# A change to a kernel

A Trainium2 kernel in raw Bass. Each change is traced through the code before it is run; then its result is given, and at the end why.

## The inputs

From the reference program:

~~~python
kernel_name = 'mk_adaln_d2_jaxref_r8_912b45'
~~~

The reference program's inputs, by name, type and shape:

~~~text
L0_attn_x: float32 [2, 2048, 128]
L0_attn_Wq: float32 [128, 128]
L0_attn_Wk: float32 [128, 128]
L0_attn_Wv: float32 [128, 128]
L0_ffn_w_gate: float32 [352, 128]
L0_ffn_w_up: float32 [352, 128]
L0_ffn_w_down: float32 [128, 352]
L0_c: float32 [2, 128]
L0_wmod: float32 [128, 768]
L1_attn_qk: float32 [128, 128]
L1_attn_ov: float32 [128, 128]
L1_ffn_gate_w: float32 [8, 128]
L1_ffn_lb_bias: float32 [8]
L1_ffn_expert_gate_w: float32 [8, 64, 128]
L1_ffn_expert_up_w: float32 [8, 64, 128]
L1_ffn_expert_down_w: float32 [8, 128, 64]
L1_ffn_shared_gate_w: float32 [128, 128]
L1_ffn_shared_up_w: float32 [128, 128]
L1_ffn_shared_down_w: float32 [128, 128]
L1_c: float32 [2, 128]
L1_wmod: float32 [128, 768]
~~~

## The kernel

This version passes the check below. Parts that the changes do not touch are left out, as marked.

~~~python
from contextlib import ExitStack
import concourse.bass as bass
import numpy as np
from concourse import mybir
P = 128
BATCH, SEQ, D = 2, 2048, 128
TILES = SEQ // P
GROUP = 4
GROUPS = TILES // GROUP
BANK = 512
INNER = 352
BLOCK = 16
EXPERTS, EI, SI = 8, 64, 128
PAIRS = EXPERTS // 2
UNITS = PAIRS + 1
K_TILES = -(-INNER // P)
# ... lines 17 to 19 left out
ROUND = 1.5 * 2.0 ** 22
# ... lines 21 to 38 left out
    tiles = [(j, P) for j in range(i + 1)]
# ... lines 40 to 55 left out
def group_at(slot, first):
    g, off = divmod(slot - first, GROUP)
    return g if off == 0 and 0 <= g < GROUPS else None
def early_group(slot, first):
    g, off = divmod(slot - first, 2)
    return g if off == 0 and 1 <= g < GROUPS else None
def input_turns(batch, slot):
    firsts = (("fp4_first", FFN_LAG), ("fp4_rest", FFN_LAG + 1), ("norm2", DOWN_LAG + GROUP + 1), ("norm3", TILES + GROUP + 2))
    turns = [(kind, group_at(slot, first)) for kind, first in firsts if group_at(slot, first) is not None]
    if slot == NEXT_SLOT and batch + 1 < BATCH:
# ... lines 66 to 68 left out
MOE_W_BANK, MOE_W_LOW_SLOT = 3, 23
# ... lines 70 to 74 left out
SECOND_SLOT, WEIGHT_SLOT = ROUTE_SLOT + 2, ROUTE_SLOT + 3
SPLIT_SLOTS = {27: (0,), 28: (1,), 31: (2, 3)}
NORM3_AT, LOGITS_AT, WEIGHTS_AT, TOTALS_AT, SUMS_AT = 2, 3, 5, 7, 10
UNSEL_AT = {4: 1, 9: 2, 12: 3}
DOWN_BANK = 6
# ... lines 80 to 85 stand in the diff
def pair_used_by(m):
    return max((k for k in range(m) if moe_pair(k) == moe_pair(m)), default=None)
def moe_steps(units, lead):
    steps, done = [], 0
    for m in range(units):
        n = 0 if m < lead else 1 if m - done <= MOE_LAG else 2
        steps.append(list(range(done, done + n)))
        done += n
    return steps + [[n] for n in range(done, units)]
# ... lines 95 to 105 left out
def turn_order(batch):
    order = []
    for s in range(SLOTS):
        order += input_turns(batch, s)
        for c in range(len(turn_chunks(*divmod(s, TILES)))):
# ... lines 111 to 125 left out
def build(nc, x, cos, sin, wq, wk, wv, w_gate, w_up, w_down, c0, wmod0, qk, ov, gate_w, lb_bias,
          e_gate, e_up, e_down, s_gate, s_up, s_down, c1, wmod1, out):
    ctx = ExitStack()
    with ctx:
        def sb(name, shape, dt=F32):
            return ctx.enter_context(nc.sbuf_tensor(name, shape, dt))
        def sem(name):
            return ctx.enter_context(nc.semaphore(name))
        x_sb = sb("x_sb", [P, BATCH * TILES, P])
# ... lines 135 to 138 left out
        RAW_AT = {name: n for n, name in enumerate(RAW)}
        moe_raw = sb("moe_raw", [P, 3 * UNITS, P])
        EDGE_TILE = EDGE_FROM // GROUP * GROUP
# ... lines 142 to 160 left out
        COLUMNS = ((0, 0), (0, 1), (1, 0), (1, 1), (1, 3), (1, 4), (1, 5), (0, 2), (0, 5))
        GB1, GA0, GB0 = 6, 7, 8
        mod_col = sb("mod_col", [P, BATCH, len(COLUMNS)])
        ident = sb("ident", [P, P])
# ... lines 165 to 168 left out
        unpick = sb("unpick", [P, PAIRS, P], BF16)
# ... lines 170 to 217 left out
        unselT = rope_cos[:].bitcast(BF16)
        UNSEL_TILES = ALL // UNSEL_TURNS
# ... lines 220 to 225 left out
        moe_h = [t[:, k * BANK:(k + 1) * BANK] for t in moe_h_wide for k in range(4)] + [t[:] for t in (xq, qa, qp, xqT)]
        PRODUCTS = len(moe_h)
        LEAD = PRODUCTS - 1
        moe_s, moe_y = (probs[:, 0, n * 2 * BANK:(n + 1) * 2 * BANK].rearrange("p (k n) -> p k n", n=BANK)
                        for n in range(2))
        moe_s_at = [moe_s[:, 0, :], moe_s[:, 1, :], moe_y[:, 1, :]]
        moe_h_parts = [t[:].rearrange("p (k n) -> p k n", n=BANK) for t in h_parts]
# ... lines 233 to 240 left out
        DOWN_AT = 2 * UNITS * P
        SPLIT_AT_ONCE = DOWN_AT + P
        ps = ctx.enter_context(nc.psum_tensor("ps", [P, 8 * BANK], F32))
        def bank(n, a=0, b=BANK, rows=P):
            return ps[0:rows, n * BANK + a:n * BANK + b]
        TURN, OUT_AT, GATE, UP = 4, 5, 6, 7
        DOWN = slice(2 * P, 3 * P)
        SUMS = bank(7, 3 * P, 3 * P + 2 * EXPERTS)
# ... lines 249 to 259 left out
        out_stored = sem("out_stored")
# ... lines 261 to 287 left out
        var_ready = [sem(f"var_ready_{k}") for k in ("inner", "first")]
        rstd_ready = [sem(f"rstd_ready_{k}") for k in ("inner", "first")]
# ... lines 290 to 310 left out
        unselT_ready = sem("unselT_ready")
        unsel_zeroed = sem("unsel_zeroed")
        moe_w_turned = sem("moe_w_turned")
        moe_w_copied = sem("moe_w_copied")
        moe_w_ready = sem("moe_w_ready")
# ... lines 316 to 321 stand in the diff
        moe_product = sem("moe_product")
        moe_h_high = sem("moe_h_high")
        moe_in_high = sem("moe_in_high")
        moe_in_ready = sem("moe_in_ready")
        moe_down = sem("moe_down")
        moe_y_ready = sem("moe_y_ready")
        moe_turned = sem("moe_turned")
        out_ready = sem("out_ready")
        x_view = x.rearrange("b (t p) d -> p b t d", p=P)
        out_view = out.rearrange("b (t p) d -> p (b t) d", p=P)
# ... lines 332 to 342 left out
        def _(sp):
            for l, c in enumerate((c0, c1)):
                sp.dma_start(raw[2 * l:2 * l + 2, RAW_AT["c"], :], c).then_inc(c_loaded, 16)
            for l, w in enumerate((wmod0, wmod1)):
                sp.dma_start(wmod_sb[:, l, :], w).then_inc(c_loaded, 16)
            for name, w in (("wq", wq), ("wk", wk), ("wv", wv)):
                sp.dma_start(raw[:, RAW_AT[name], :], w).then_inc(attn_w_loaded, 16)
            sp.dma_start(raw[0:EXPERTS, RAW_AT["gate_w"], :], gate_w).then_inc(attn_w_loaded, 16)
            def load_x(b, t, n, loaded):
                sp.dma_start(x_sb[:, b * TILES + t:b * TILES + t + n, :], x_view[:, b, t:t + n]).then_inc(loaded, 16)
            def load_rope(a, z, loaded):
                sp.dma_start(rope_cos[:, a:z], cos[:, a:z]).then_inc(loaded, 16)
                sp.dma_start(rope_sin[:, a:z], sin[:, a:z]).then_inc(loaded, 16)
            load_x(0, 0, TILES // 2, x_first_loaded)
            whole = INNER // P
            for name, w in (("g", w_gate), ("u", w_up)):
                at = fp4_at[name]
                sp.dma_start(fp4_raw[:, at:at + whole * P].rearrange("p (k h) -> p k h", h=P),
                             w[0:whole * P, :].rearrange("(k p) h -> p k h", p=P)).then_inc(fp4_w_loaded, 16)
                sp.dma_start(fp4_raw[0:INNER - whole * P, at + whole * P:at + (whole + 1) * P],
                             w[whole * P:, :]).then_inc(fp4_w_loaded, 16)
            sp.dma_start(fp4_raw[:, fp4_at["d"]:], w_down).then_inc(fp4_w_loaded, 16)
            load_rope(0, BANK, rope_first_loaded)
            load_x(0, TILES // 2, TILES // 2, x_loaded)
            sp.dma_start(qk_sb[:], qk).then_inc(layer1_w_loaded, 16)
            sp.dma_start(ov_raw[:], ov).then_inc(layer1_w_loaded, 16)
            sp.dma_start(lb_row[:], lb_bias.partition_broadcast(P)).then_inc(layer1_w_loaded, 16)
            load_rope(BANK, SEQ, rope_loaded)
            load_x(1, 0, TILES, x_loaded)
            sp.wait_ge(edge_zeroed, 1)
            for b in range(BATCH):
                for g in range(EDGE_TILE // GROUP, GROUPS):
                    sp.wait_ge(v_ready, b * 2 * GROUPS + g + 1)
                    if b and g == EDGE_TILE // GROUP:
                        sp.wait_ge(x_attn, (b - 1) * SLOTS + TILES)
                    done = b * (GROUPS - EDGE_TILE // GROUP) + g - EDGE_TILE // GROUP
                    if done:
                        sp.wait_ge(v_edge_loaded, 16 * done)
                    tiles = slice(g * GROUP - EDGE_TILE, (g + 1) * GROUP - EDGE_TILE)
                    sp.dma_start(v_edge[P - 1:P, tiles, :], v_sb[0:1, g * GROUP:(g + 1) * GROUP, :]).then_inc(v_edge_loaded, 16)
            EDGES = BATCH * (GROUPS - EDGE_TILE // GROUP)
            sp.wait_ge(v_edge_loaded, 16 * EDGES)
            sp.wait_ge(x_attn, (BATCH - 1) * SLOTS + TILES)
            for n, (shared, pairs) in enumerate(((s_gate, e_gate), (s_up, e_up), (s_down, e_down))):
                at = n * UNITS
                sp.dma_start(moe_raw[:, at, :], shared).then_inc(moe_w_loaded, 16)
                if n < 2:
                    sp.dma_start(moe_raw[:, at + 1:at + UNITS, :],
                                 pairs.rearrange("(q a) i h -> (a i) q h", a=2)).then_inc(moe_w_loaded, 16)
                else:
                    sp.dma_start(moe_raw[:, at + 1:at + UNITS, :].rearrange("h q (a i) -> h (q a) i", a=2),
# ... lines 394 to 403 stand in the diff
            for name in ("g", "u"):
                at = fp4_at[name] + (K_TILES - 1) * P
                pool.wait_ge(zeroed, 1 + (name == "u"))
                pool.memset(fp4_raw[K_SIZE[-1]:P, at:at + P], 0.0).then_inc(zeroed, 1)
            pool.wait_ge(zeroed, 3)
# ... lines 409 to 413 left out
            pool.memset(unpick[:], 0.0).then_inc(zeroed, 1)
# ... lines 415 to 417 left out
            pool.affine_select(out=ident[:], in_=ident[:], compare_op=ALU.not_equal, fill=1.0, base=0,
# ... lines 419 to 423 left out
            uv = unpick[:].rearrange("p q (a i) -> p q a i", a=2)
# ... lines 425 to 427 left out
            pool.tensor_copy(ident_b[:], ident[:]).then_inc(consts, 1)
# ... lines 429 to 431 left out
            def scale_and_shift(kinds, n):
                rows = slice(0, kinds)
# ... lines 434 to 436 left out
                pool.tensor_scalar(minus_mean[:, rows, :], mv[:, rows, :, 0], -1.0, None, ALU.mult)
                pool.tensor_tensor(rstd[:, rows, :], veps[:, rows, :], half[:, rows, :], ALU.pow).then_inc(rstd_ready[0], 1)
                pool.wait_ge(rstd_ready[0], n)
                pool.tensor_tensor(shift[:, rows, :], minus_mean[:, rows, :], rstd[:, rows, :],
                                   ALU.mult).then_inc(shift_ready, 1)
# ... lines 442 to 445 left out
            pool.tensor_tensor(fp4_q, fp4_q, fp4_abs, ALU.add).then_inc(fp4_rounded, 1)
            pool.wait_ge(fp4_rounded, 1)
            pool.tensor_tensor(fp4_q, fp4_q, fp4_abs, ALU.subtract).then_inc(fp4_rounded, 1)
            pool.wait_ge(fp4_rounded, 2)
            pool.tensor_tensor(blocks(fp4_q), blocks(fp4_q), fp4_wide(1), ALU.mult).then_inc(fp4_rounded, 1)
            for b in range(BATCH):
                def modulate_1(g):
                    tiles = [xn[:, g, t * P:(t + 1) * P] for t in range(GROUP)]
                    first = b * TILES + g * GROUP
                    def add_shift(t):
                        pool.wait_ge(h_scaled, first + t + 1)
                        pool.tensor_tensor(tiles[t], tiles[t], mod_row_now[:, 0, :], ALU.add).then_inc(h_shifted, 1)
                    for t in range(GROUP):
                        pool.wait_ge(xn1_ready, first + t + 1)
                        pool.tensor_tensor(tiles[t], tiles[t], mod_row_now[:, 1, :], ALU.mult).then_inc(h_scaled, 1)
# ... lines 461 to 463 left out
                def hq_scaled(n):
# ... lines 465 to 467 left out
                    pool.tensor_tensor(hq[:, n % 2, :], ha[:], hp[:], ALU.add).then_inc(hq_step, 1)
                    pool.wait_ge(hq_step, b * 2 * TILES + 2 * n + 1)
                    pool.tensor_tensor(hq[:, n % 2, :], hq[:, n % 2, :], hp[:], ALU.subtract).then_inc(hq_step, 1)
                    pool.wait_ge(hq_step, b * 2 * TILES + 2 * n + 2)
                    blocks = hq[:, n % 2, :].rearrange("p (k e) -> p k e", e=BLOCK)
                    pool.tensor_tensor(blocks, blocks, qh[:, 2, :].unsqueeze(2).to_broadcast(
                        [P, INNER // BLOCK, BLOCK]), ALU.mult).then_inc(hq_ready, 1)
                def xq_scaled(g):
# ... lines 476 to 478 left out
                    for part, (a, z) in enumerate(FP4_PARTS):
                        cols, done = slice(a * P, z * P), b * 4 * GROUPS + 4 * g + 2 * part
                        pool.tensor_tensor(xq[:, cols], qa[:, cols], qp[:, cols], ALU.add).then_inc(xq_step, 1)
# ... lines 482 to 492 left out
                def rope_low(g, which):
                    high, low = (t[:, g * BANK:(g + 1) * BANK] for t in (k_parts, q_parts)[which])
                    pool.wait_ge(rope_high, b * ROPE_SUMS + 2 * (g - 1) + which + 1)
                    pool.tensor_tensor(low, rope_t[:, 2 * which, :], high.bitcast(F32), ALU.subtract).then_inc(q_ready, 1)
                def keys_low(g):
                    cols = slice(g * BANK, (g + 1) * BANK)
# ... lines 499 to 501 left out
                def q1_low(g):
                    cols = slice(g * BANK, (g + 1) * BANK)
# ... lines 504 to 511 left out
                def moe_w_low(k):
                    cols = slice(k * BANK, min((k + 1) * BANK, SPLIT_AT_ONCE))
# ... lines 514 to 516 left out
                for s in range(SLOTS):
                    at = lambda first: group_at(s, first)
# ... lines 519 to 551 left out
        def _(pe):
# ... lines 553 to 557 left out
            for n, (l, chunk) in enumerate(COLUMNS):
                mm = pe.matmul(bank(3, 2 * n, 2 * n + 2), wmod_sb[:, l, chunk * P:(chunk + 1) * P],
# ... lines 560 to 564 left out
            for b in range(BATCH):
                mm = pe.matmul(bank(2, b * P, (b + 1) * P), silu_cb[:, 2 + b, :], wmod_sb[:, 1, 2 * P:3 * P],
                               start=True, stop=True)
            mm.then_inc(setup_pe, 1)
            def turn_normed(g, dst=TURN):
                for t in range(GROUP):
                    mm = pe.transpose(bank(dst, t * P, (t + 1) * P), xn[:, g, t * P:(t + 1) * P], ident[:])
# ... lines 572 to 579 left out
            for n, group in enumerate(SETUP_T):
# ... lines 581 to 598 left out
                for k, src in enumerate(group):
                    mm = pe.transpose(bank(TURN + n % GROUP, k * P, k * P + src.shape[0], src.shape[1]), src,
# ... lines 601 to 603 left out
            def score_products(s, c):
# ... lines 605 to 607 left out
                last = c == len(score_chunks(layer, i)) - 1
# ... lines 609 to 640 left out
            for b in range(BATCH):
# ... lines 642 to 645 left out
                def turn_group(key):
                    kind, g = key
                    if kind in ("fp4_first", "fp4_rest"):
# ... lines 649 to 651 left out
                        for t in range(*FP4_PARTS[part]):
                            mm = pe.transpose(bank(TURN, t * P, (t + 1) * P), xq[:, t * P:(t + 1) * P], ident[:])
# ... lines 654 to 688 left out
                def scores(s, c):
# ... lines 690 to 692 left out
                    done = min(c, len(score_chunks(*divmod(s - 1, TILES))) - 1)
# ... lines 694 to 701 left out
                def turn_probs(s, c):
                    layer, i = divmod(s, TILES)
                    first, chunk = c * BANK, turn_chunks(layer, i)[c]
                    last = first + sum(size for _, size in chunk)
# ... lines 706 to 708 left out
                    for k, (j, size) in enumerate(chunk):
                        mm = pe.transpose(bank(TURN, k * P, (k + 1) * P, size),
# ... lines 711 to 717 left out
                def values(s, c):
# ... lines 719 to 725 left out
                    for k, (j, size) in enumerate(chunks[c]):
                        n = TURNS_BEFORE[layer, i] + c
                        mm = pe.matmul(bank(OUT_AT, 0, V_W), probsT[0:size, n % 4, k * P:(k + 1) * P],
# ... lines 729 to 753 left out
                def turn_hq(n):
                    pe.wait_ge(hq_ready, b * TILES + n + 1)
                    bank_free(("hq", n))
                    for k, size in enumerate(K_SIZE):
                        mm = pe.transpose(bank(TURN, k * P, (k + 1) * P, size),
                                          hq[:, n % 2, k * P:k * P + size], ident[:])
                    mm.then_inc(turned, 1)
                def down(n):
                    out_of_bank(("hq", n))
                    outputs_read(n + DOWN_LAG)
                    for k, size in enumerate(K_SIZE):
                        mm = pe.matmul(bank(OUT_AT, DOWN.start, DOWN.stop), hqT[0:size, k * P:(k + 1) * P],
# ... lines 766 to 782 left out
                def logits(g):
# ... lines 784 to 790 left out
                    for t in range(GROUP):
                        at = b * SEQ + (g * GROUP + t) * P
                        mm = pe.matmul(bank(UP, t * EXPERTS, (t + 1) * EXPERTS), hT_all[:, at:at + P],
                                       router_T[:], start=True, stop=True)
                    mm.then_inc(logits_ready, 1)
                def turn_moe_w(s, k):
# ... lines 797 to 799 left out
                    for n in range(k * GROUP, min((k + 1) * GROUP, 3 * UNITS)):
                        mm = pe.transpose(bank(MOE_W_BANK, n % GROUP * P, (n % GROUP + 1) * P), moe_raw[:, n, :], ident[:])
                    mm.then_inc(moe_w_turned, 1)
                def turn_unsel(k):
# ... lines 804 to 807 left out
                    for n in range(UNSEL_TILES):
                        half_tile = bank(GATE, n * EI, (n + 1) * EI).bitcast(BF16)
                        mm = pe.transpose(half_tile, unsel[:, k * UNSEL_TILES + n, :], ident_b[:])
                    mm.then_inc(unsel_turned, 1)
                for s in range(SLOTS):
                    following = len(score_chunks(*divmod(s + 1, TILES))) if s + 1 < SLOTS else 0
                    n = len(turn_chunks(*divmod(s, TILES)))
# ... lines 815 to 848 left out
            def moe_gate_up(m):
                g, u = divmod(m, UNITS)
                pair = 2 * moe_pair(m)
                if pair_used_by(m) is not None:
                    pe.wait_ge(moe_product, pair_used_by(m) + 1)
                if pair == TURN and m < 3:
                    pe.wait_ge(x_attn, BATCH * SLOTS)
                if u == 0:
                    pe.wait_ge(moe_in_ready, g + 1)
# ... lines 858 to 867 stand in the diff
                pe.matmul(dst, weights[0], high, start=start, stop=False)
# ... lines 869 to 888 stand in the diff
                    pe.wait_ge(totals_ready, 2)
                    pe.matmul(SUMS, ones[:], totals[:, 0, :], start=True, stop=False)
                    pe.matmul(SUMS, ones[:], totals[:, 1, :], start=False, stop=True).then_inc(sums_ready, 1)
                if m < MOE_ALL:
                    moe_gate_up(m)
# ... lines 894 to 900 left out
                    turn_unsel(UNSEL_AT[m])
                for n in outs:
                    if n == 0:
                        pe.wait_ge(unselT_ready, UNSEL_TURNS)
                        pe.wait_ge(mean_ready, 1)
# ... lines 906 to 912 stand in the diff
            act.activation(silu_c[:], bank(TURN, 0, 2 * BATCH), ACT.Silu).then_inc(setup_act, 1)
            def turned_group(n):
                act.wait_ge(setup_pe, n + 4)
                return bank(TURN + n % GROUP)
            src = turned_group(0)
            for n, (plain, rot) in enumerate(((wqT, wqrT), (wkT, wkrT))):
                cols = src[:, n * P:(n + 1) * P]
                act.activation(plain[:], cols, ACT.Copy)
                from_pairs, to_pairs = (t.rearrange("p (i two) -> p i two", two=2) for t in (cols, rot[:]))
                act.activation(to_pairs[:, :, 0], from_pairs[:, :, 1], ACT.Copy, scale=-1.0)
                act.activation(to_pairs[:, :, 1], from_pairs[:, :, 0], ACT.Copy)
            act.activation(router_T[:], src[:, 2 * P:2 * P + EXPERTS], ACT.Copy).then_inc(setup_act, 1)
            act.activation(wv_g[:].rearrange("p b n -> p (b n)"), turned_group(1)[:, 0:BATCH * P],
                           ACT.Copy).then_inc(setup_act, 1)
            act.wait_ge(turned, 1)
            act.activation(hT[:, 0:BANK], bank(TURN), ACT.Identity, scale=mod_col[:, 0, 1:2],
                           bias=mod_col[:, 0, 0:1]).then_inc(copied, 1)
            act.wait_ge(fp4_rounded, 3)
            for b in range(BATCH):
                act.activation(fp4_d[:, b, :], fp4_q[:, fp4_at["d"]:], ACT.Copy,
                               scale=mod_col[:, b, GB0:GB0 + 1]).then_inc(fp4_gated, 1)
            for n in range(2):
                act.activation(w_guT[:, n * INNER:(n + 1) * INNER], turned_group(2 + n)[:, 0:INNER],
                               ACT.Copy).then_inc(setup_act, 1)
            for b in range(BATCH):
                src = turned_group(4 + b).rearrange("p (k n) -> p k n", n=P)
                act.activation(w_dg[:, b, 0:K_TILES - 1, :], src[:, 0:K_TILES - 1, :], ACT.Copy)
                act.activation(w_dg[0:K_SIZE[-1], b, K_TILES - 1, :], src[0:K_SIZE[-1], K_TILES - 1, :],
                               ACT.Copy).then_inc(setup_act, 1)
            def put_v_at(g, n, src=UP):
# ... lines 943 to 945 left out
                act.activation(v_sb[:, g * GROUP:(g + 1) * GROUP, 0:P],
                               bank(src).rearrange("p (t d) -> p t d", d=P), ACT.Copy).then_inc(v_ready, 1)
# ... lines 948 to 954 left out
            for b in range(BATCH):
                def filled(key):
                    act.wait_ge(turned, TURN_AT[b, *key] + 1)
                def copy_group(key, src=TURN):
                    kind, g = key
                    filled(key)
                    if kind in ("fp4_first", "fp4_rest"):
                        a, z = FP4_PARTS[kind == "fp4_rest"]
                        act.activation(xqT[:, a * P:z * P], bank(TURN, a * P, z * P), ACT.Copy).then_inc(copied, 1)
                        return
                    scale = {"norm0": 1, "next": 1, "norm2": 3, "norm3": 5}[kind]
                    mod = mod_next if kind == "next" else mod_now
                    args = dict(scale=mod[:, scale:scale + 1], bias=mod[:, scale - 1:scale])
                    cols = slice(g * BANK, (g + 1) * BANK)
                    if kind == "norm2":
                        act.activation(h_parts[0][:, cols], bank(TURN), ACT.Identity, **args)
                    if kind != "norm3":
                        act.activation(hT[:, cols], bank(TURN), ACT.Identity, **args).then_inc(copied, 1)
# ... lines 973 to 975 left out
                def normalise(kind, t, g):
                    return act.activation(xn[:, g, t * P:(t + 1) * P], x_sb[:, b * TILES + g * GROUP + t, :], ACT.Identity,
                                          scale=rstd[:, kind, t:t + 1], bias=shift[:, kind, t:t + 1])
# ... lines 979 to 991 left out
                def put_projected(s):
# ... lines 993 to 995 left out
                    if g is not None:
# ... lines 997 to 999 left out
                        act.activation(q_parts[0][:, g * BANK:(g + 1) * BANK], projected, ACT.Copy,
                                       scale=float(D) ** -0.5).then_inc(q_high, 1)
                    if v is not None:
                        put_v(v, GROUPS + v, SPARE_V if in_spare_banks(s) else UP)
                def exp(s, c):
                    start, width = score_chunks(*divmod(s, TILES))[c]
                    if c == 0:
                        act.wait_ge(max_ready, b * SLOTS + s + 1)
                        if s >= 2:
                            last = len(turn_chunks(*divmod(s - 2, TILES))) - 1
# ... lines 1010 to 1038 left out
                def router_score(tiles, function, scale):
                    act.activation(rt[0][:, tiles, :], logits_sb[:, tiles, :], function, scale=scale).then_inc(sigm_ready, 1)
                def copy_moe_w(k):
                    act.wait_ge(moe_w_turned, k + 1)
                    cols = slice(k * BANK, min((k + 1) * BANK, 3 * UNITS * P))
# ... lines 1044 to 1046 left out
                    act.activation(moe_w_full[:, cols], bank(MOE_W_BANK, 0, cols.stop - cols.start), ACT.Copy).then_inc(moe_w_copied, 1)
                def copy_unsel(k):
                    act.wait_ge(unsel_turned, k + 1)
                    act.activation(unselT[:, 2 * k * BANK:2 * (k + 1) * BANK], bank(GATE).bitcast(BF16),
                                   ACT.Copy).then_inc(unselT_ready, 1)
                def round_rope(g, which):
                    act.wait_ge(rope_summed, b * ROPE_SUMS + 2 * (g - 1) + which + 1)
                    act.activation((k_parts, q_parts)[which][0][:, g * BANK:(g + 1) * BANK], rope_t[:, 2 * which, :],
                                   ACT.Copy).then_inc(rope_high, 1)
                act.activation(mod_now[:], mod_col[:, bass.ds(b, 1), :].rearrange("p a n -> p (a n)"), ACT.Copy)
                act.activation(mod_next[:], mod_col[:, bass.ds(BATCH - 1 - b, 1), :].rearrange("p a n -> p (a n)"),
                               ACT.Copy).then_inc(setup_act, 1)
# ... lines 1059 to 1064 left out
                for s in range(SLOTS):
                    n = len(score_chunks(*divmod(s, TILES)))
                    turns = len(turn_chunks(*divmod(s, TILES)))
# ... lines 1068 to 1071 left out
                    if b + 1 == BATCH and s == ROUTE_SLOT:
                        act.wait_ge(logits_sum, EARLY // GROUP)
                        router_score(slice(0, EARLY), ACT.Exp, -1.0)
# ... lines 1075 to 1096 left out
                    if b + 1 == BATCH and s == SLOTS - 1:
                        copy_unsel(0)
                if b + 1 < BATCH:
                    put_v_at(0, (b + 1) * 2 * GROUPS)
                    copy_group(("norm3", GROUPS - 1))
# ... lines 1102 to 1122 stand in the diff
                if m == NORM3_AT:
                    copy_group(("norm3", GROUPS - 1), GATE)
                if m == LOGITS_AT:
                    act.wait_ge(logits_sum, BATCH * GROUPS)
                    router_score(slice(EARLY, ALL), ACT.Sigmoid, 1.0)
                if m in UNSEL_AT:
                    copy_unsel(UNSEL_AT[m])
                for n in outs_at(m + SPLIT_AHEAD):
                    high_part(n)
# ... lines 1132 to 1139 stand in the diff
            def link(ins):
                steps[0] += 1
                ins.then_inc(dve_step, 1)
                dve.wait_ge(dve_step, steps[0])
            dve.wait_ge(setup_act, 1)
            dve.wait_ge(zeroed, 10)
            for n in range(2 * BATCH):
                last = dve.tensor_scalar(silu_cb[:, n, :], ones[:], silu_c[:, n:n + 1], None, ALU.mult)
            last.then_inc(setup_dve, 1)
            def at_least_quarter(dst, src, shape):
                w = src.shape[-1] * src.shape[-2]
                up, low = (t[:, 0:w].rearrange(shape, b=BATCH) for t in (up_t, low_t))
                link(dve.tensor_scalar(up, src, 0.25, None, ALU.max))
                link(dve.tensor_scalar(low, src, -0.25, None, ALU.min))
                link(dve.scalar_tensor_tensor(out=up, in0=src, scalar=0.0, in1=up, op0=ALU.is_ge, op1=ALU.mult))
                link(dve.scalar_tensor_tensor(out=low, in0=src, scalar=0.0, in1=low, op0=ALU.is_lt, op1=ALU.mult))
                link(dve.tensor_tensor(dst, up, low, ALU.add))
            def send_statistics(kind, kinds, link):
# ... lines 1158 to 1161 left out
                rows = slice(kind, kind + kinds)
                dve.tensor_scalar(veps[:, rows, :], mv[:, rows, :, 1], LN_EPS, None, ALU.add).then_inc(var_ready[kind // 2], 1)
            def first_tile(batch, t):
                return x_sb[:, bass.ds(batch * TILES + t, 1), :].rearrange("p t d -> p (t d)")
            def first_statistics(batch, g, link):
                for t in range(GROUP):
                    ins = dve.bn_stats(bn[:, 2, t, :], first_tile(batch, g * GROUP + t))
                link(ins)
                send_statistics(2, 1, link)
            def first_normalise(b, batch, g):
                dve.wait_ge(rstd_ready[1], (b + 1) * GROUPS + g + 1)
                for t in range(GROUP):
                    ins = dve.tensor_scalar(xn[:, g, t * P:(t + 1) * P], first_tile(batch, g * GROUP + t), mv[:, 2, t, 0:1],
                                            rstd[:, 2, t:t + 1], ALU.subtract, ALU.mult)
                ins.then_inc(xn0_ready, 1)
            def first_rotate(b, which, link):
                high, low = (t[:, 0:BANK] for t in (k_parts, q_parts)[which])
                total = rope_t[:, 2 * which, :]
                for n in range(2):
                    dve.wait_ge(proj_ready, (b + 1) * 5 * GROUPS + 2 * which + n + 1)
                    dve.tensor_tensor(rope_t[:, 2 * which + n, :], bank((GATE, UP)[n]),
                                      (rope_cos, rope_sin)[n][:, 0:BANK], ALU.mult).then_inc(roped, 1)
# ... lines 1184 to 1186 left out
                dve.tensor_tensor(low, total, high.bitcast(F32), ALU.subtract).then_inc(q_ready, 1)
# ... lines 1188 to 1190 left out
            cols = bank(3, 0, 2 * len(COLUMNS)).rearrange("p (n b) -> p b n", b=BATCH)
# ... lines 1192 to 1196 left out
            for b in range(BATCH):
                last = dve.tensor_scalar(wv_s[:, b, :], raw[:, RAW_AT["wv"], :], mod_col[:, b, GA0:GA0 + 1], None,
                                         ALU.mult)
            last.then_inc(setup_dve, 1)
# ... lines 1201 to 1210 left out
            dve.tensor_scalar(fp4_abs, fp4_abs, 1.0, ROUND, ALU.max, ALU.mult).then_inc(fp4_scaled, 1)
# ... lines 1212 to 1236 left out
            scores, key, first, second, rest, weight = rt
# ... lines 1238 to 1274 left out
            def mean_weights():
# ... lines 1276 to 1279 left out
                for a in range(2):
                    rows = slice(a * EI, (a + 1) * EI)
                    last = dve.tensor_tensor(mean_c[rows, :], by_half(SUMS[:, 0:EXPERTS])[rows, :, a],
# ... lines 1283 to 1291 left out
            def split_input(g):
                src = hT_all[:, g * BANK:(g + 1) * BANK]
                high, low = (moe_in[g % GROUPS][:, part, :] for part in range(2))
# ... lines 1295 to 1299 left out
            for b in range(BATCH):
# ... lines 1301 to 1310 left out
                def normalise_in_slot(s):
                    at = lambda first: group_at(s, first + 1)
# ... lines 1313 to 1317 left out
                def rotate(g, which, banks):
                    cols = slice(g * BANK, (g + 1) * BANK)
# ... lines 1320 to 1370 left out
                def quantise(a, m, src, n_blocks, scales, last_wait):
# ... lines 1372 to 1382 left out
                    last = dve.tensor_scalar(m, m, 1.0, ROUND, ALU.max, ALU.mult)
# ... lines 1384 to 1390 left out
                def combine(n):
# ... lines 1392 to 1394 left out
                    dve.scalar_tensor_tensor(out=silu_g[:, n % 2, :], in0=silu_g[:, n % 2, :], scalar=0.5,
                                             in1=bank(UP, 0, INNER), op0=ALU.mult, op1=ALU.mult).then_inc(gu_used, 1)
# ... lines 1397 to 1402 left out
                def add_down(n):
                    dve.wait_ge(down_ready, b * TILES + n + 1)
                    dve.tensor_tensor(x_tile(n), x_tile(n), bank(OUT_AT, DOWN.start, DOWN.stop),
                                      ALU.add).then_inc(x_ffn, 1)
                    dve.wait_ge(x_ffn, b * TILES + n + 1)
                def take_logits(g):
                    dve.wait_ge(logits_ready, b * GROUPS + g + 1)
                    dve.tensor_tensor(logits_sb[:, bass.ds(b * TILES + g * GROUP, GROUP), :], bank(UP, 0, GROUP * EXPERTS).rearrange(
                        "p (t e) -> p t e", e=EXPERTS), lb_row[:].unsqueeze(1).to_broadcast([P, GROUP, EXPERTS]),
                                      ALU.add).then_inc(logits_sum, 1)
                link(dve.tensor_copy(mod_row_now[:], mod_row[:, bass.ds(b, 1), :, :].rearrange("p a k n -> p (a k) n")))
                def route_in(s):
                    if s == ROUTE_SLOT:
                        first_choice(slice(0, EARLY), 1)
                    if s == SECOND_SLOT:
                        second_choice(slice(0, EARLY))
                    if s == WEIGHT_SLOT:
                        choice_weights(slice(0, EARLY))
                        add_totals(slice(0, EARLY), 0)
                    if s == UNSEL_WRITE_SLOT:
                        dve.wait_ge(unsel_zeroed, 1)
                        write_unsel(slice(0, EARLY))
                    for g in SPLIT_SLOTS.get(s, ()):
                        split_input(g)
                for s in range(SLOTS):
                    following = len(score_chunks(*divmod(s + 1, TILES))) if s + 1 < SLOTS else 0
# ... lines 1429 to 1454 left out
                    if group_at(s, LOGIT_SLOT) is not None:
                        take_logits(group_at(s, LOGIT_SLOT))
                if b + 1 < BATCH:
                    normalise_in_slot(SLOTS + 1)
                    first_maximum(b)
# ... lines 1460 to 1477 stand in the diff
                    product(m)
                if m == 0:
                    normalise_in_slot(SLOTS + 1)
                if m == NORM3_AT:
                    take_logits(GROUPS - 1)
# ... lines 1483 to 1494 left out
                g, u = divmod(m, UNITS)
                if u == 1 and GROUPS <= g + 1 < BATCH * GROUPS:
                    split_input(g + 1)
                for n in outs_at(m + SPLIT_AHEAD):
                    low_part(n)
# ... lines 1500 to 1506 stand in the diff
        "L1_ffn_shared_down_w", "L1_c", "L1_wmod"]
def rope_tables():
    i = np.arange(D // 2, dtype=np.float32)
    theta = np.float32(10000.0) ** (np.float32(-2.0) * i / np.float32(D))
    angle = np.arange(SEQ, dtype=np.float32)[:, None] * theta[None, :]
    scale = np.float32(D ** -0.25)
    return [np.ascontiguousarray(np.repeat(f(angle) * scale, 2, axis=1).T.astype(np.float32)) for f in (np.cos, np.sin)]
# ... lines 1514 to 1530 left out
~~~

## The check

Each version is built for the chip and then run in the instruction-level simulator with its race detector on. The run must end, and the outputs must be finite and agree with the reference within bounds. A version can fail by a data race, a semaphore race, a deadlock, NaN or inf, wrong values, a read of memory that it has not written, or a refusal by the build. The simulator fills memory that was never written with NaN and refuses most reads of bytes that still belong to an earlier tile.

## Change 1, to the kernel above

~~~diff
--- before.py
+++ after.py
@@ -80,6 +80,17 @@
 SPLIT_AHEAD, ADD_Y_AFTER = 2, 1
 MOE_DEPTH, MOE_LAG = 4, 3
 TURN_Y_UNIT = 3
+LAST_UNIT = BATCH * GROUPS * UNITS - 1
+def moe_pieces(n):
+    pieces = 2 if n == LAST_UNIT else 1
+    return [(k, slice(k * BANK // pieces, (k + 1) * BANK // pieces)) for k in range(pieces)]
+LAST_GROUP = BATCH * GROUPS
+def out_group(n):
+    return LAST_GROUP if n == LAST_UNIT else n // UNITS
+def out_end(g):
+    return max(n for n in range(LAST_UNIT + 1) if out_group(n) == g)
+def out_pieces(g):
+    return moe_pieces(out_end(g))
 THREE_PAIRS = 15
 def moe_pair(m):
     return m % 3 if m < THREE_PAIRS else m % 2
@@ -316,6 +327,7 @@
         sums_ready = sem("sums_ready")
         mean_ready = sem("mean_ready")
         totals_ready = sem("totals_ready")
+        moe_gate_ready = sem("moe_gate_ready")
         moe_gu_ready = sem("moe_gu_ready")
         moe_silu = sem("moe_silu")
         moe_h_ready = sem("moe_h_ready")
@@ -394,10 +406,15 @@
                                  pairs.rearrange("e h i -> h e i")).then_inc(moe_w_loaded, 16)
             for b in range(BATCH):
                 for g in range(GROUPS):
-                    sp.wait_ge(out_ready, b * GROUPS + g + 1)
-                    sp.dma_start(out_view[:, bass.ds(b * TILES + g * GROUP, GROUP), :],
-                                 x_sb[:, bass.ds(b * TILES + g * GROUP, GROUP), :]).then_inc(out_stored, 16)
-            sp.wait_ge(out_stored, 16 * BATCH * GROUPS)
+                    done = b * GROUPS + g
+                    if done == LAST_GROUP - 1:
+                        done = LAST_GROUP
+                    for k, cols in out_pieces(done):
+                        sp.wait_ge(out_ready, done + 1 + k)
+                        first = b * TILES + g * GROUP + cols.start // P
+                        tiles = slice(first, first + (cols.stop - cols.start) // P)
+                        sp.dma_start(out_view[:, tiles, :], x_sb[:, tiles, :]).then_inc(out_stored, 16)
+            sp.wait_ge(out_stored, 16 * (LAST_GROUP - 1 + len(out_pieces(LAST_GROUP))))
         @block.gpsimd
         def _(pool):
             pool.memset(ident[:], 0.0).then_inc(zeroed, 1)
@@ -858,10 +875,11 @@
                 if u == 1 and g % 2 == 0:
                     pe.wait_ge(unselT_ready, g // 2 + 1)
                 high, low = (moe_in[g % GROUPS][:, part, :] for part in range(2))
-                three_passes(bank(pair), u * P, high, low, True, u == 0)
+                mm = three_passes(bank(pair), u * P, high, low, True, u == 0)
                 if u:
-                    pe.matmul(bank(pair), unpick[:, u - 1, :], unselT[:, g * BANK:(g + 1) * BANK],
-                              start=False, stop=True)
+                    mm = pe.matmul(bank(pair), unpick[:, u - 1, :], unselT[:, g * BANK:(g + 1) * BANK],
+                                   start=False, stop=True)
+                mm.then_inc(moe_gate_ready, 1)
                 three_passes(bank(pair + 1), (UNITS + u) * P, high, low, True, True).then_inc(moe_gu_ready, 1)
             def three_passes(dst, at, high, low, start, stop):
                 weights = [w[:, at:at + P] for w in moe_w]
@@ -869,20 +887,25 @@
                 pe.matmul(dst, weights[0], low, start=False, stop=False)
                 return pe.matmul(dst, weights[1], high, start=False, stop=stop)
             def moe_out(n):
-                g, u = divmod(n, UNITS)
-                pe.wait_ge(moe_h_ready, n + 1)
-                if u == 0 and g >= 2:
+                g, u = out_group(n), n % UNITS
+                first, last = n == 0 or out_group(n - 1) != g, n == out_end(g)
+                if first and g >= 2:
                     pe.wait_ge(moe_y_ready, g - 1)
-                high, low = (t[:, n % MOE_DEPTH, :] for t in moe_h_parts)
-                three_passes(bank(DOWN_BANK + g % 2), DOWN_AT + u * P, high, low, u == 0, u == UNITS - 1).then_inc(moe_down, 1)
+                for k, cols in moe_pieces(n):
+                    pe.wait_ge(moe_h_ready, n + 1 + k)
+                    high, low = (t[:, n % MOE_DEPTH, cols] for t in moe_h_parts)
+                    three_passes(bank(DOWN_BANK + g % 2)[:, cols], DOWN_AT + u * P, high, low, first,
+                                 last).then_inc(moe_down, 1)
             def turn_y(g):
-                pe.wait_ge(moe_y_ready, g + 1)
                 pe.wait_ge(moe_product, THREE_PAIRS)
                 if g >= 2:
                     pe.wait_ge(out_ready, g - 1)
-                for t in range(GROUP):
-                    mm = pe.transpose(bank(TURN + g % 2, t * P, (t + 1) * P), moe_y[:, g % 2, t * P:(t + 1) * P], ident[:])
-                mm.then_inc(moe_turned, 1)
+                for k, cols in out_pieces(g):
+                    pe.wait_ge(moe_y_ready, g + 1 + k)
+                    for t in range(cols.start // P, cols.stop // P):
+                        mm = pe.transpose(bank(TURN + g % 2, t * P, (t + 1) * P), moe_y[:, g % 2, t * P:(t + 1) * P],
+                                          ident[:])
+                    mm.then_inc(moe_turned, 1)
             pe.wait_ge(moe_w_ready, 3)
             for m, outs in enumerate(plan):
                 if m == SUMS_AT:
@@ -906,7 +929,8 @@
                     moe_out(n)
                     if n % UNITS == TURN_Y_UNIT and n >= UNITS:
                         turn_y(n // UNITS - 1)
-            turn_y(BATCH * GROUPS - 1)
+            turn_y(LAST_GROUP - 1)
+            turn_y(LAST_GROUP)
         @block.scalar
         def _(act):
             act.wait_ge(setup_pe, 1)
@@ -1102,21 +1126,25 @@
                     first_exp(b)
                     act.wait_ge(copied, TURN_AT[b, "norm3", GROUPS - 1] + 1)
             def silu(m):
-                act.wait_ge(moe_gu_ready, m + 1)
+                act.wait_ge(moe_gate_ready, m + 1)
                 if pair_used_by(m) is not None:
                     act.wait_ge(moe_product, pair_used_by(m) + 1)
                 act.activation(moe_s_at[moe_pair(m)], bank(2 * moe_pair(m)), ACT.Silu).then_inc(moe_silu, 1)
             def high_part(n):
-                act.wait_ge(moe_product, n + 1)
                 if n >= MOE_DEPTH:
                     act.wait_ge(moe_down, n - MOE_DEPTH + 1)
-                act.activation(moe_h_parts[0][:, n % MOE_DEPTH, :], moe_h[n % PRODUCTS], ACT.Copy).then_inc(moe_h_high, 1)
+                for k, cols in moe_pieces(n):
+                    act.wait_ge(moe_product, n + 1 + k)
+                    act.activation(moe_h_parts[0][:, n % MOE_DEPTH, cols], moe_h[n % PRODUCTS][:, cols],
+                                   ACT.Copy).then_inc(moe_h_high, 1)
             def put_y(g):
-                act.wait_ge(moe_down, (g + 1) * UNITS)
                 if g >= 2:
                     act.wait_ge(moe_turned, g - 1)
-                act.activation(moe_y[:, g % 2, :], bank(DOWN_BANK + g % 2), ACT.Copy,
-                               scale=mod_col[:, g // GROUPS, GB1:GB1 + 1]).then_inc(moe_y_ready, 1)
+                for k, cols in out_pieces(g):
+                    act.wait_ge(moe_down, out_end(g) + 1 + k)
+                    batch = min(g // GROUPS, BATCH - 1)
+                    act.activation(moe_y[:, g % 2, cols], bank(DOWN_BANK + g % 2)[:, cols], ACT.Copy,
+                                   scale=mod_col[:, batch, GB1:GB1 + 1]).then_inc(moe_y_ready, 1)
             act.activation(tick_silu[:], ones[:, 0:1], ACT.Silu)
             silu(0)
             for m in range(len(plan) + SPLIT_AHEAD):
@@ -1132,8 +1160,8 @@
                 if m + 1 < MOE_ALL:
                     silu(m + 1)
                 for n in outs_at(m):
-                    if n % UNITS == UNITS - 1:
-                        put_y(n // UNITS)
+                    if n == out_end(out_group(n)):
+                        put_y(out_group(n))
         @block.vector
         def _(dve):
             steps = [0]
@@ -1460,18 +1488,26 @@
                     take_logits(GROUPS - 1)
             def product(m):
                 dve.wait_ge(moe_silu, m + 1)
+                dve.wait_ge(moe_gu_ready, m + 1)
                 if m >= PRODUCTS:
                     dve.wait_ge(moe_h_ready, m - PRODUCTS + 1)
-                dve.tensor_tensor(moe_h[m % PRODUCTS], moe_s_at[moe_pair(m)], bank(2 * moe_pair(m) + 1),
-                                  ALU.mult).then_inc(moe_product, 1)
+                for _, cols in moe_pieces(m):
+                    dve.tensor_tensor(moe_h[m % PRODUCTS][:, cols], moe_s_at[moe_pair(m)][:, cols],
+                                      bank(2 * moe_pair(m) + 1)[:, cols], ALU.mult).then_inc(moe_product, 1)
             def low_part(n):
-                high, low = (t[:, n % MOE_DEPTH, :] for t in moe_h_parts)
-                dve.wait_ge(moe_h_high, n + 1)
-                dve.tensor_tensor(low, moe_h[n % PRODUCTS], high.bitcast(F32), ALU.subtract).then_inc(moe_h_ready, 1)
+                for k, cols in moe_pieces(n):
+                    high, low = (t[:, n % MOE_DEPTH, cols] for t in moe_h_parts)
+                    dve.wait_ge(moe_h_high, n + 1 + k)
+                    dve.tensor_tensor(low, moe_h[n % PRODUCTS][:, cols], high.bitcast(F32),
+                                      ALU.subtract).then_inc(moe_h_ready, 1)
             def add_y(g):
-                dve.wait_ge(moe_turned, g + 1)
-                tiles = x_sb[:, g * GROUP:(g + 1) * GROUP, :].rearrange("p t d -> p (t d)")
-                dve.tensor_tensor(tiles, tiles, bank(TURN + g % 2), ALU.add).then_inc(out_ready, 1)
+                at = min(g, LAST_GROUP - 1) * GROUP
+                if g == LAST_GROUP:
+                    dve.wait_ge(out_ready, g)
+                for k, cols in out_pieces(g):
+                    dve.wait_ge(moe_turned, g + 1 + k)
+                    tiles = x_sb[:, at:at + GROUP, :].rearrange("p t d -> p (t d)")[:, cols]
+                    dve.tensor_tensor(tiles, tiles, bank(TURN + g % 2)[:, cols], ALU.add).then_inc(out_ready, 1)
             LATE = slice(EARLY, ALL)
             for m in range(len(plan) + SPLIT_AHEAD):
                 if m < MOE_ALL:
@@ -1500,7 +1536,8 @@
                 for n in outs_at(m - ADD_Y_AFTER) if m >= ADD_Y_AFTER else []:
                     if n % UNITS == TURN_Y_UNIT and n >= UNITS:
                         add_y(n // UNITS - 1)
-            add_y(BATCH * GROUPS - 1)
+            add_y(LAST_GROUP - 1)
+            add_y(LAST_GROUP)
 _INS = ["L0_attn_x", "L0_attn_Wq", "L0_attn_Wk", "L0_attn_Wv", "L0_ffn_w_gate", "L0_ffn_w_up", "L0_ffn_w_down",
         "L0_c", "L0_wmod", "L1_attn_qk", "L1_attn_ov", "L1_ffn_gate_w", "L1_ffn_lb_bias", "L1_ffn_expert_gate_w",
         "L1_ffn_expert_up_w", "L1_ffn_expert_down_w", "L1_ffn_shared_gate_w", "L1_ffn_shared_up_w",
~~~

### Trace

**Step 1, the hunks in order.**
- Constants: `LAST_UNIT` = 2·4·5−1 = 39 and `LAST_GROUP` = 8. `moe_pieces(39)` gives columns 0:256 and 256:512; every other unit gives 0:512. `out_group` makes unit 39 its own group 8, so group 7 is units 35–38.
- New semaphore `moe_gate_ready`.
- SP stores: the last store becomes two, on `out_ready` and `out_stored`.
- `moe_gate_up`: the gate matmul increments the new semaphore.
- `moe_out`, `turn_y`: pieces; banks 6/7 and 4/5; `moe_h_ready`, `moe_down`, `moe_y_ready`, `moe_turned`.
- PE tail: `turn_y(7)` and `turn_y(8)`.
- Scalar: `silu`, `high_part`, `put_y`; buffers `moe_h_parts`, `moe_y`.
- Scalar loop: `put_y` is issued at `out_end`.
- Vector: `product`, `low_part`, `add_y`.
- Vector tail: `add_y(7)` and `add_y(8)`.

**Step 2, the helper functions.** `out_end(0)` = 4, `out_end(6)` = 34, `out_end(7)` = 38, `out_end(8)` = 39. Hence `out_pieces(g)` has one piece for g = 0..7 and two for g = 8. Final counts are `moe_product`, `moe_h_high`, `moe_h_ready` and `moe_down` at 41 each, and `moe_y_ready`, `moe_turned` and `out_ready` at 10 each.

**Step 3, the gate split.** `silu(m)` now waits on `moe_gate_ready`, m+1, in place of `moe_gu_ready`. Can it read a gate that is still accumulating? For u = 0, `mm` is the last of the three passes; for u > 0 it is the `unpick` matmul with `stop=True`. Both end the group. While `silu` reads `bank(2 * moe_pair(m))`, the PE writes `bank(pair + 1)`, a different bank. `product` reads that up bank, and the added `dve.wait_ge(moe_gu_ready, m + 1)` covers it. Overwriting the pair waits for `moe_product` of the previous user, and that product had waited for `moe_silu`; both banks are then free. `pair_used_by` never exceeds 38, so the doubled count of unit 39 does not disturb it.

**Step 4, the product chain.** For m = 0, `product` brings `moe_product` to 1; for m = 20, to 21; for m = 39, to 40 and 41. `high_part(39)` waits for 40, then 41. `low_part(39)` waits for `moe_h_high` 40, 41. `moe_out(39)` waits for `moe_h_ready` 40, 41. Slot 39 % 4 = 3 was used by unit 35, and `high_part(39)` waits for `moe_down` 36, which is `moe_out(35)` done. Reads and writes use the same `cols`. This chain is consistent.

**Step 5, bank reuse between groups.** Group 7 starts at n = 35: `first` holds because `out_group(34)` = 6, and the PE waits for `moe_y_ready` 6, so `put_y(5)` has emptied bank 7. Group 8 starts at n = 39 in bank 6 and waits for `moe_y_ready` 7, so `put_y(6)` has emptied bank 6. The values of `first` and `last` for n = 39 are both True, so each piece starts its own accumulation. Does the second `start=True` spoil piece 0? The Trainium skill's PSUM page says that this clears the bits over the bank, not the data, and piece 0 has ended. The numbers survive.

**Step 6, bank 6 while the two pieces are handled.** The PE issues for k = 0 `three_passes(bank(6)[:, 0:256], ...)` and increments `moe_down` to 40. It then waits only for `moe_h_ready` 41 and issues three matmuls into `bank(6)[:, 256:512]`. The Scalar engine in `put_y(8)` waits for `moe_turned` 7, then for `moe_down` at `out_end(g) + 1 + k` = 40, and reads `bank(DOWN_BANK + g % 2)[:, cols]`, bank 6 columns 0:256, on all 128 partitions.

Does anything order that read against the second piece's writes? The PE's second piece depends on `low_part` k = 1, which depends on `high_part` k = 1, which depends on `product` k = 1. None of these waits for `moe_y_ready` 9. The wait `pe.wait_ge(moe_y_ready, g - 1)` asks for 7 only. In the other direction, the first read asks for 40 and not 41. So a TensorE write and a ScalarE read of bank 6, same quadrants, are unordered.

The bytes are disjoint: 0:256 against 256:512. The PSUM page nevertheless states that two engines in one bank and quadrant at once collide even at disjoint columns, and that the guard must go by bank. The read is released exactly when piece 0 ends, with the PE's next piece released by the DVE at about the same time.

**Step 7, did the order exist before?** The removed `act.wait_ge(moe_down, (g + 1) * UNITS)` released the read only when all of the group's matmuls had ended, and the next user of that bank waited for `moe_y_ready`. The change opens a bank to the reader while its writer has work left. Elsewhere, `down(n)` calls `outputs_read(n + DOWN_LAG)` before writing columns `DOWN` of bank `OUT_AT`; its body is left out and cannot be used as proof.

**Step 8, bank 4 in `turn_y(8)`.** The PE transposes tiles 0 and 1 into bank 4 columns 0:256 after `moe_y_ready` 9 and brings `moe_turned` to 9. `add_y(8)` k = 0 waits for `moe_turned` 9 and for `out_ready` 8, then reads bank 4 columns 0:256. The PE goes on to tiles 2 and 3 of the same bank after `moe_y_ready` 10, with no wait for `out_ready` 9. This is a second unordered pair, TensorE write against VectorE read in one bank. Reuse against the old group is closed by `pe.wait_ge(out_ready, g - 1)` = 7, which is `add_y(6)`.

**Step 9, deadlock.** Scalar: `put_y(7)` is issued at n = 38 and asks for `moe_down` 39 and `moe_turned` 6 (`turn_y(5)`, issued after `moe_out(33)`). `put_y(8)` asks for `moe_turned` 7, given by `turn_y(6)` after `moe_out(38)`; that one needs `out_ready` 5 from `add_y(4)`, far earlier. `high_part(39)` is issued `SPLIT_AHEAD` steps before `put_y(8)`. The PE tail needs `moe_y_ready` 8, 9, 10; the Vector tail needs `moe_turned` 8, 9, 10. No cycle appears.

**Step 10, the residual and the stores.** Groups 7 and 8 both add into tiles 28–31. `add_y(8)` waits for `out_ready` 8 first, which closes the read after write. SP sets `done` = 8, waits for `out_ready` 9 and 10, and stores tiles 28:30 and 30:32. The total is 7 + 2 = 9 stores, and 16·(8−1+2) = 144 agrees. `min(g // GROUPS, BATCH - 1)` gives batch 1 for g = 8, so the scale index stays in bounds.

**Step 11, operands.** Starts at column 256 of fp32 are aligned, and each 256-column matmul stays in one bank. No new memory is taken.

**Step 12, weighing.** Counts, values and termination hold. The weak point is PSUM banks 6 and 4 at the tail, where a reader is released while the PE is free to write the other half of the same bank. A checker that only compares bytes would let it pass; one that follows the bank rule stops at bank 6 first, Scalar read in `put_y(8)` against PE write in `moe_out(39)`. The forecast is a data race in the form of a PSUM bank conflict.

Verdict before the run: it fails with a data race (chance of passing: 33 in 100).

### Result

The version failed with a data race.

~~~text
PsumBankConflict: PSUM bank conflict (core 0): Activation READ(ps) and the earlier PE WRITE(ps) both use PSUM bank 6, partitions 0-31, and nothing orders them: the earlier instruction is PE instruction #2918 and engine Activation is only synchronized with PE instructions through #2915.
Prior Instruction I-5069 :  PE Matmult out=[dt.float32@ps_set+3328:[[4096, 128], [1, 256]]] in=[dt.float32r@h_high_set+1792:[[2048, 128], [1, 256]], dt.float32r@k_low_set+1792:[[2048, 128], [1, 128]]] start_tensor_calc=False stop_tensor_calc=True tile_size=(128, 128) tile_position=(0, 0)  update:S[moe_down]++1
Current Instruction I-6632 : ACT Activation wait:S[moe_down]>=40 out=[dt.float32@probs_set+1024:[[4096, 128], [1, 256]]] in=[dt.float32@ps_set+3072:[[4096, 128], [1, 256]], 0, dt.float32@mod_col_set+15:[[18, 128], [1, 1]], 0] func=ActivationFunctionType.Copy  update:S[moe_y_ready]++1
~~~

## Trying a fix

Step 6 found this: the Activation wait on moe_down>=40 reads bank 6 at offset 3072 while PE #2918, the second piece at 3328, is unordered, sync reaching only #2915. Step 8 names the same slip in bank 4. Each second piece needs its own freed bank.

~~~diff
--- before.py
+++ after.py
@@ -890,20 +890,20 @@
                 g, u = out_group(n), n % UNITS
                 first, last = n == 0 or out_group(n - 1) != g, n == out_end(g)
-                if first and g >= 2:
-                    pe.wait_ge(moe_y_ready, g - 1)
                 for k, cols in moe_pieces(n):
+                    if first and g >= 2:
+                        pe.wait_ge(moe_y_ready, g - 1 + k)
                     pe.wait_ge(moe_h_ready, n + 1 + k)
                     high, low = (t[:, n % MOE_DEPTH, cols] for t in moe_h_parts)
-                    three_passes(bank(DOWN_BANK + g % 2)[:, cols], DOWN_AT + u * P, high, low, first,
+                    three_passes(bank(DOWN_BANK + (g + k) % 2)[:, cols], DOWN_AT + u * P, high, low, first,
                                  last).then_inc(moe_down, 1)
             def turn_y(g):
                 pe.wait_ge(moe_product, THREE_PAIRS)
-                if g >= 2:
-                    pe.wait_ge(out_ready, g - 1)
                 for k, cols in out_pieces(g):
+                    if g >= 2:
+                        pe.wait_ge(out_ready, g - 1 + k)
                     pe.wait_ge(moe_y_ready, g + 1 + k)
                     for t in range(cols.start // P, cols.stop // P):
-                        mm = pe.transpose(bank(TURN + g % 2, t * P, (t + 1) * P), moe_y[:, g % 2, t * P:(t + 1) * P],
-                                          ident[:])
+                        mm = pe.transpose(bank(TURN + (g + k) % 2, t * P, (t + 1) * P),
+                                          moe_y[:, g % 2, t * P:(t + 1) * P], ident[:])
                     mm.then_inc(moe_turned, 1)
             pe.wait_ge(moe_w_ready, 3)
@@ -1144,5 +1144,5 @@
                     act.wait_ge(moe_down, out_end(g) + 1 + k)
                     batch = min(g // GROUPS, BATCH - 1)
-                    act.activation(moe_y[:, g % 2, cols], bank(DOWN_BANK + g % 2)[:, cols], ACT.Copy,
+                    act.activation(moe_y[:, g % 2, cols], bank(DOWN_BANK + (g + k) % 2)[:, cols], ACT.Copy,
                                    scale=mod_col[:, batch, GB1:GB1 + 1]).then_inc(moe_y_ready, 1)
             act.activation(tick_silu[:], ones[:, 0:1], ACT.Silu)
@@ -1508,5 +1508,5 @@
                     dve.wait_ge(moe_turned, g + 1 + k)
                     tiles = x_sb[:, at:at + GROUP, :].rearrange("p t d -> p (t d)")[:, cols]
-                    dve.tensor_tensor(tiles, tiles, bank(TURN + g % 2)[:, cols], ALU.add).then_inc(out_ready, 1)
+                    dve.tensor_tensor(tiles, tiles, bank(TURN + (g + k) % 2)[:, cols], ALU.add).then_inc(out_ready, 1)
             LATE = slice(EARLY, ALL)
             for m in range(len(plan) + SPLIT_AHEAD):
~~~

The second pieces move to banks 7 and 5, while readers keep banks 6 and 4. The new waits ask for moe_y_ready 8, given by put_y(7), and out_ready 8, given by add_y(7), so the previous group has left each bank. Neither producer depends on the piece that waits, so no deadlock appears. Counts, columns and totals stay the same. The remaining risk is a further fault in the left-out lines, hidden by the first stop. Chance of passing: 88 in 100.

The patched version passed the check.

The run confirms that the patched version ends without a conflict in the simulator; it was not run on a chip. The patch cures the fault: bank 7 is written after `put_y(7)` has read it, bank 5 after `add_y(7)`. Only the readers of the first pieces keep banks 6 and 4; with `(g + k) % 2` the readers of the second pieces move to banks 7 and 5 as well. A bank of its own is one cure and not the only one: a PE wait for the reader of the first piece, `moe_y_ready` 9 for bank 6 and `out_ready` 9 for bank 4, would also order the pairs. It gives up the freedom of the second piece's matmuls to overlap `put_y(7)`, and keeps the split. The hunks for banks 4 and 5 were not tested alone, and no other printed place needs mending.

## Why change 1 failed

The columns are disjoint, so the deciding rule is the PSUM skill page's: two engines may not use one bank × quadrant at once, whichever bytes they touch. Where the two overlap on the chip, the hardware raises `PSUM_COLLISION` and the read mostly returns wrong data; near the edge of the overlap it can do so without the error.

The old kernel was protected by `act.wait_ge(moe_down, (g + 1) * UNITS)`, which waited for every matmul of the group.

The trace in hindsight. Step 6 decided it and holds. Recounted: 39 + 2 = 41 products, 8 + 2 = 10 outputs, 16·9 = 144 for the stores.

Step 8's second pair, PE transposes of tiles 2 and 3 against the Vector read of bank 4, also stands in the code. The message does not name it, as the run stopped earlier, so it was not shown by a run. The patched version lacks it, since the second half goes to bank 5.

The result settles step 12's doubt: for two engines in one PSUM bank × quadrant the checker follows banks, not bytes. Step 9's finding of no cycle fits the passing run of the patched version, which keeps those waits and adds one for `moe_y_ready` 8 and one for `out_ready` 8. Step 7 left `outputs_read` open, and nothing rested on it.

To carry over. When a PSUM result is split so that a reader starts on its first half, check that the matmuls or transposes of the second half go to another bank or other quadrants, or that a wait orders them against that reader, in either direction; disjoint columns of one bank × quadrant are not enough.
